# A change to a kernel

A Trainium2 kernel in raw Bass. Each change is traced through the code before it is run; then its result is given, and at the end why.

## The inputs

From the reference program:

~~~python
kernel_name = 'mk_flamingo_gated_d1_seqx_r8_348f5e'
~~~

The reference program's inputs, by name, type and shape:

~~~text
x: float32 [8, 128, 256]
ctx_2048: float32 [8, 128, 256]
g_xattn: float32 [1]
g_ffn: float32 [1]
L0_xattn_ssm_kernel: float32 [16, 256]
L0_xattn_D: float32 [16]
L0_ffn_router_w: float32 [256, 8]
L0_ffn_router_b: float32 [8]
L0_ffn_expert_w: float32 [8, 256, 256]
L0_ffn_expert_b: float32 [8, 256]
L0_ffn_out_w: float32 [256, 256]
L0_ffn_out_b: float32 [256]
~~~

## The kernel

This version passes the check below. Parts that the changes do not touch are left out, as marked.

~~~python
from contextlib import ExitStack
import concourse.bass as bass
from concourse import mybir
F32 = mybir.dt.float32
F32R = mybir.dt.float32r
U32 = mybir.dt.uint32
ALU = mybir.AluOpType
ACT = mybir.ActivationFunctionType
P = 128
HD = 8
HB = HD // 2
EPS = 1e-5
RING = 4
SLOTS = 6
RAW = 4
LOADS = 4
TOEP = ((0, 1), (1, 3), (4, 4), (8, 4), (12, 4))
BY_VECTOR = (0, 13, 18, 23, 28)
FOLDED = (2, 4)
WARM_UP = (12, 1, 6, 1, 5, 5)
SUMS = (16, 18, 19, 21)
ZTS = (27, 29, 30, 31)
ROUTER_SPLIT = 27
X_SCALES, X1_SCALES = 13, 27
ROUTER_REL = 15
WREL = (17, 21, 27)
RAW_SPLITS = (0, 1, 3, 5, 7)
LATE_SUMS = (1, 2, 3, 4)
LATE_ZTS = (10, 10, 12, 12)
LATE_ROUTE = 13
PROJECTION_SPLIT = 6
MIXED = (13, 15, 19, 21, 23, 25, 29)
PROJECTED = 5
def flamingo_kernel(nc, x, ctx_in, g_xattn, g_ffn, ssm_kernel, ssm_d, router_w, router_b, expert_w, expert_b,
                    out_w, out_b, out):
    B, S, L = x.shape
    H = ssm_kernel.shape[0]
    E = expert_w.shape[0]
    C = L // P
    G = 2
    BG = B // G
    CB = C * BG
    ND = HB * HD
    NP = ND + HB
    HX = HD + HB - 1
    BL = B // LOADS
    EP = E // 2
    assert S == P and H * HD == P and L == C * P and C == 2 and E * 4 * L * 4 <= 16 * 2048
    with ExitStack() as stack:
        def sb(name, shape, dt=F32):
            return stack.enter_context(nc.sbuf_tensor(name, shape, dt))
        def sem(name):
            return stack.enter_context(nc.semaphore(name))
        x_t = sb("x_t", [P, B * L])
        ctx_t = sb("ctx_t", [P, B * L])
        q_t = sb("q_t", [P, B * L])
        ctxT_t = sb("ctxT_t", [P, G * H * HX * CB])
        qT_t = sb("qT_t", [P, G * H * HX * CB])
        kv_t = sb("kv_t", [P, SLOTS * CB * NP])
        toep_t = sb("toep_t", [P, H * L])
        zq_t = sb("zq_t", [P, G * CB * HD * P])
        w_hi_t = sb("w_hi_t", [P, C * E * L], F32R)
# ... lines 63 to 72 left out
        obias = sb("obias", [P, L])
        rw_t = sb("rw_t", [P, C * E])
        rwlast = sb("rwlast", [P, E])
        rw_hi = sb("rw_hi", [P, C * E], F32R)
# ... lines 77 to 100 left out
        scratch = nc.dram_tensor("kpad_dram", [H, L + P], F32, kind="Internal").ap()
        xv = x_t[:, :].rearrange("p (b l) -> p b l", b=B)
        cv = ctx_t[:, :].rearrange("p (b l) -> p b l", b=B)
        qv = q_t[:, :].rearrange("p (b l) -> p b l", b=B)
# ... lines 105 to 113 left out
        zT_lo = zT_lo_t[:, :].rearrange("p (b c n) -> p b c n", b=B, c=C)
        raw = ctx_t[:, :].rearrange("p (r c n) -> p r c n", r=RAW, c=C)
        wlast = wlast_t[:, :].rearrange("p (e n) -> p e n", e=E)
        mix = mix_t[:, :].rearrange("p (s n) -> p s n", s=BG)
        taps, kpad = mix_t[0:H, 0:L], mix_t[0:H, L:2 * L + P]
# ... lines 119 to 124 left out
        lgT_sb = qT_t[0:E, 0:BG * P]
        rw = rw_t[:, :].rearrange("p (c n) -> p c n", c=C)
        topiv = topi[:, :].rearrange("p (b e) -> p b e", b=BG)
        tops = top[:, :].rearrange("p (b e) -> p b e", b=BG)
# ... lines 129 to 131 left out
        ring = [stack.enter_context(nc.psum_tensor(f"ring{i}", [P, 512], F32)) for i in range(RING)]
        red = [stack.enter_context(nc.psum_tensor(f"red{i}", [P, 512], F32)) for i in range(2)]
        zbank = stack.enter_context(nc.psum_tensor("zbank", [P, 512], F32))
        obank = stack.enter_context(nc.psum_tensor("obank", [P, 512], F32))
# ... lines 136 to 145 left out
        x_in = [sem(f"x_in{i}") for i in range(LOADS)]
        x_rows_in = [sem(f"x_rows_in{b}") for b in range(B)]
        toeplitz_in = [sem(f"toeplitz_in{i}") for i in range(len(TOEP))]
        router_in = sem("router_in")
        router_bias_in = sem("router_bias_in")
        last_rows_in = sem("last_rows_in")
        weights_in = [sem(f"weights_in{i}") for i in range(E)]
        bias_in = [sem(f"bias_in{i}") for i in range(E)]
# ... lines 154 to 169 left out
        bias_added = sem("bias_added")
        context_transposed = sem("context_transposed")
        queries_transposed = sem("queries_transposed")
        convolved = sem("convolved")
# ... lines 174 to 197 left out
        dve_products_ready = sem("dve_products_ready")
        dve_folded = sem("dve_folded")
        row_stats_ready = sem("row_stats_ready")
        moments_ready = sem("moments_ready")
# ... lines 202 to 210 left out
        tops_copied = sem("tops_copied")
        gap_ready = sem("gap_ready")
        indices_ready = sem("indices_ready")
        gate_pair_ready = sem("gate_pair_ready")
        hits_ready = sem("hits_ready")
        gates_ready = sem("gates_ready")
        mixed_in = sem("mixed_in")
        out_weights_low_ready = sem("out_weights_low_ready")
        mixture_low_ready = sem("mixture_low_ready")
        y_ready = sem("y_ready")
        block = stack.enter_context(nc.Block())
        BLOCKS = [(b, k) for k in range(EP) for b in range(BG)] + [(b, k) for b in range(BG, B) for k in range(EP)]
        def due(schedule, n):
            return [i for i, at in enumerate(schedule) if at == n]
        def added(b, k):
            return 2 * BLOCKS.index((b, k)) + 2
        def rows(src, b0, n):
            return src[b0:b0 + n].rearrange("b s l -> s b l")
        def load(eng, dst, src, done, i):
            eng.dma_start(dst[:, BL * i:BL * (i + 1), :], rows(src, BL * i, BL)).then_inc(done[i], 16)
        def by_channel(src, b):
            return bass.AP(src.tensor, b * S * L, [[L, HD], [HD * L, H], [1, L]])
        def everywhere(src, offset, n):
            return bass.AP(src.tensor, offset, [[0, P], [1, n]])
        def backwards(tensor, width, offset):
            return bass.AP(tensor, offset + P - 1, [[width, P], [P, C], [-1, P]])
        def windows(tensor, g, h):
            return bass.AP(tensor, (g * H + h) * HX * CB, [[G * H * HX * CB, P], [CB, HB], [1, HD * CB]])
        def raw_weights(sp, e):
            if e >= RAW:
                sp.wait_ge(weights_high_ready, e - RAW + 1)
                sp.wait_ge(weights_low_ready, e - RAW + 1)
            sp.dma_start(raw[:, e % RAW], expert_w[e].rearrange("(c p) n -> p c n", c=C)).then_inc(weights_in[e], 16)
        def raw_bias(sp, e):
            sp.wait_ge(weights_in[e], 16)
            sp.dma_start(raw[P - 1:P, e % RAW, 1, :], expert_b[e:e + 1, :]).then_inc(bias_in[e], 16)
        @block.sync
        def _(sp):
            sp.dma_start(taps[:, :], ssm_kernel).then_inc(taps_in, 16)
            sp.dma_start(dcol[:, :], ssm_d.rearrange("(h a) -> h a", a=1)).then_inc(taps_in, 16)
            sp.wait_ge(taps_reversed, 1)
            sp.wait_ge(constants_ready, 1)
            sp.dma_start(scratch, kpad[:, :]).then_inc(scratch_written, 16)
            for i in range(2, LOADS):
                load(sp, cv, ctx_in, context_in, i)
            sp.wait_ge(scratch_written, 16)
            for i, (h, n) in enumerate(TOEP):
                src = bass.AP(scratch.tensor, h * (P + L), [[1, P], [P + L, n], [1, L]])
                sp.dma_start(toep[:, h:h + n, :], src).then_inc(toeplitz_in[i], 16)
            for i in range(2, LOADS):
                load(sp, xn, x, x_in, i)
            for b in range(B):
                sp.dma_start(xv[:, b, :], by_channel(x, b)).then_inc(x_rows_in[b], 16)
            sp.dma_start(wlast, bass.AP(expert_w.tensor, (L - 1) * L,
                                        [[0, P], [L * L, E], [1, L]])).then_inc(last_rows_in, 16)
            sp.dma_start(rw, router_w.rearrange("(c p) n -> p c n", c=C)).then_inc(router_in, 16)
            sp.dma_start(rwlast[:, :], everywhere(router_w, (L - 1) * E, E)).then_inc(router_in, 16)
            sp.dma_start(obias[:, :], everywhere(out_b, 0, L)).then_inc(out_bias_in, 16)
            sp.dma_start(ow, out_w.rearrange("(c p) n -> p c n", c=C)).then_inc(out_weights_in, 16)
            sp.wait_ge(router_in, 32)
            sp.dma_start(rw_t[P - 1:P, E:2 * E], router_b.rearrange("(a n) -> a n", a=1)).then_inc(router_bias_in, 16)
            sp.wait_ge(context_transposed, B // BL)
            for e in range(RAW):
                raw_weights(sp, e)
            for e in range(RAW):
                raw_bias(sp, e)
            raw_weights(sp, RAW)
            for e in range(RAW + 1, E):
                raw_weights(sp, e)
                raw_bias(sp, e - 1)
            raw_bias(sp, E - 1)
            for b in range(B):
                sp.wait_ge(y_ready, b + 1)
                sp.dma_start(by_channel(out, b), xv[:, b, :]).then_inc(results_out, 16)
            sp.wait_ge(results_out, 16 * B)
        def by_vector(n):
            return n in BY_VECTOR
        def products(eng, n, done):
            g, h = divmod(n, H)
            if n % H < 2:
                eng.wait_ge(context_evacuated, 4 * (g + 1))
            if n >= SLOTS:
                eng.wait_ge(convolved, n - SLOTS + 1)
            head = ctxT[:, g, h].rearrange("p i a -> p (i a)")
            dst = kv[:, n % SLOTS].rearrange("p n a -> p (n a)")
            eng.tensor_tensor(dst[:, 0:ND * CB].rearrange("p (d i) -> p d i", d=HB),
                              head[:, 0:HD * CB].unsqueeze(1).to_broadcast([P, HB, HD * CB]), windows(ctxT_t, g, h),
                              ALU.mult)
            eng.tensor_tensor(dst[:, ND * CB:NP * CB], head[:, 0:HB * CB], head[:, HB * CB:HD * CB],
                              ALU.mult).then_inc(done, 1)
        def fold(eng, g, i, done):
            eng.wait_ge(read_out, (g + 1) * H)
            terms = zq[:, g].rearrange("p i n a -> p i (n a)")
            eng.tensor_tensor(terms[:, i], terms[:, i], terms[:, HB + i], ALU.add).then_inc(done, 1)
        @block.gpsimd
        def _(pool):
            def inverse_std(n):
                pool.tensor_tensor(rstd[:, BG * n:BG * (n + 1)], vareps[:, BG * n:BG * (n + 1)], neghalf[:, :],
                                   ALU.pow).then_inc(inverse_std_ready, 1)
            def scales(n):
                own = slice(BG * n, BG * (n + 1))
                pool.wait_ge(squares_ready, BG * n)
                pool.tensor_scalar(vareps[:, own], sumsq[:, own], 1.0 / L, EPS, ALU.mult,
                                   ALU.add).then_inc(variances_ready, 1)
                pool.wait_ge(variances_ready, n)
                inverse_std(n)
                pool.wait_ge(inverse_std_ready, n + 1)
                scale = rstd[:, own]
                if n == 1:
                    pool.wait_ge(tanh_ready, 1)
                    scale = qscale[:, own]
                    pool.tensor_scalar(scale, rstd[:, own], tgains[:, 0:1], None,
                                       ALU.mult).then_inc(late_query_scales_ready, 1)
                    pool.wait_ge(late_query_scales_ready, 1)
                pool.tensor_tensor(shift[:, own], negmean[:, own], scale, ALU.mult).then_inc(shifts_ready, 1)
            def relative(e):
                if e == 0:
                    pool.wait_ge(last_rows_in, 16)
                pool.wait_ge(bias_in[e], 16)
                r = e % RAW
                pool.tensor_tensor(raw[:, r, 0, :], raw[:, r, 0, :], wlast[:, e, :], ALU.subtract)
                pool.tensor_tensor(raw[0:P - 1, r, 1, :], raw[0:P - 1, r, 1, :], wlast[0:P - 1, e, :],
                                   ALU.subtract).then_inc(weights_relative, 1)
            def weights_low(e):
                pool.wait_ge(weights_high_ready, e + 1)
                pool.tensor_tensor(w_lo[:, :, e, :], raw[:, e % RAW], w_hi[:, :, e, :].bitcast(F32),
                                   ALU.subtract).then_inc(weights_low_ready, 1)
            pool.memset(kpad[:, L:L + P], 0.0).then_inc(constants_ready, 1)
            pool.memset(ident[:, :], 0.0).then_inc(zeroed, 1)
            pool.wait_ge(zeroed, 1)
            pool.affine_select(out=ident[:, :], in_=ident[:, :], compare_op=ALU.not_equal, fill=1.0, base=0,
                               pattern=[[-1, P]], channel_multiplier=1).then_inc(identity_ready, 1)
            pool.memset(neghalf[:, :], -0.5).then_inc(zeroed, 1)
            pool.iota(eids[:, :], pattern=[[1, E]], base=0, channel_multiplier=0,
                      allow_small_or_imprecise_dtypes=True).then_inc(constants_ready, 1)
            pool.wait_ge(zeroed, 2)
            for n in range(2 * H):
                if not by_vector(n):
                    products(pool, n, pool_products_ready)
                if n == 1:
                    pool.wait_ge(first_variances_ready, 1)
                    inverse_std(0)
                if n == X_SCALES:
                    scales(1)
                if n == ROUTER_REL:
                    pool.wait_ge(router_bias_in, 16)
                    pool.tensor_tensor(rw[:, 0], rw[:, 0], rwlast[:, :], ALU.subtract)
                    pool.tensor_tensor(rw[0:P - 1, 1], rw[0:P - 1, 1], rwlast[0:P - 1, :],
                                       ALU.subtract).then_inc(router_relative, 1)
                for i in due(WREL, n):
                    relative(i)
                for i in due(WREL, n - 2):
                    weights_low(i)
                if n == ZTS[0] - 1:
                    pool.wait_ge(queries_transposed, LOADS)
                    pool.memset(qv[:, :, L - 1:L], 1.0).then_inc(ones_ready, 1)
                if n == X1_SCALES:
                    scales(2)
            first = len(WREL)
            relative(first)
            relative(first + 1)
            fold(pool, 1, 2, pool_folded)
            weights_low(first)
            fold(pool, 1, 3, pool_folded)
            weights_low(first + 1)
            relative(first + 2)
            weights_low(first + 2)
            scales(3)
            for e in range(first + 3, E):
                relative(e)
                weights_low(e)
            for b in range(B):
                if b == 0:
                    pool.wait_ge(bias_scaled, 1)
                pool.wait_ge(z_ready, b + 1)
                pool.tensor_tensor(xv[:, b, :], xv[:, b, :], obias[:, :], ALU.add).then_inc(bias_added, 1)
        @block.scalar
        def _(act):
            act.preload_act_table(ACT.Gelu_apprx_tanh)
            for i in range(2):
                load(act, cv, ctx_in, context_in, i)
            for i in range(2):
                load(act, xn, x, x_in, i)
            act.dma_start(gains[:, 0:1], everywhere(g_xattn, 0, 1)).then_inc(gains_in, 16)
            act.dma_start(gains[:, 1:2], everywhere(g_ffn, 0, 1)).then_inc(gains_in, 16)
            def evacuate(dst, banks, ready, g, c, done):
                act.wait_ge(ready, (g + 1) * BG // BL)
                src = banks[c][:, :].rearrange("p (h i b) -> p h i b", h=H, i=HD)
                own = dst[:, g, :, :, BG * c:BG * (c + 1)]
                act.activation(own[:, :, 0:HD], src, ACT.Copy).then_inc(done, 1)
                act.activation(own[:, :, HD:HX], src[:, :, 0:HX - HD], ACT.Copy).then_inc(done, 1)
            def statistics(n):
                b, calls = n % B, n - BG
                if n >= B:
                    act.wait_ge(x1_ready, b + 1)
                elif b % BL == 0:
                    act.wait_ge(x_in[b // BL], 16)
                rows = xv if n >= B else xn
                act.activation(junk[:, 0:L], rows[:, b, :], ACT.Identity, scale=-1.0 / L,
                               accum_out=negmean[:, n:n + 1]).then_inc(means_ready, 1)
                act.wait_ge(means_ready, calls + 1)
                if calls:
                    act.wait_ge(squares_ready, calls)
                act.activation(junk[:, L:2 * L], rows[:, b, :], ACT.Square, bias=negmean[:, n:n + 1],
                               accum_out=sumsq[:, n:n + 1]).then_inc(squares_ready, 1)
            def queries(i):
                act.wait_ge(shifts_ready, 1)
                for b in range(BL * i, BL * (i + 1)):
                    act.activation(backwards(q_t, B * L, b * L), xn[:, b, :].rearrange("p (c n) -> p c n", c=C),
                                   ACT.Identity, scale=qscale[:, b:b + 1],
                                   bias=shift[:, b:b + 1]).then_inc(late_queries_ready, 1)
            def split_weights(e):
                act.wait_ge(weights_relative, e + 1)
                act.activation(w_hi[:, :, e, :], raw[:, e % RAW], ACT.Copy).then_inc(weights_high_ready, 1)
            def projection_high():
                act.wait_ge(out_weights_in, 16)
                act.activation(ow_hi_t[:, :], ow_t[:, :], ACT.Copy).then_inc(out_weights_high_ready, 1)
            def normalise(b):
                if b % BG == 0:
                    act.wait_ge(shifts_ready, 2 + b // BG)
                    act.wait_ge(ones_ready, 1)
                act.activation(qv[:, b, 0:L - 1], xv[:, b, 0:L - 1], ACT.Identity, scale=rstd[:, B + b:B + b + 1],
                               bias=shift[:, B + b:B + b + 1]).then_inc(z_ready, 1)
            def z_high(b):
                act.wait_ge(zT_ready, b + 1)
                act.activation(zT_hi[:, b].rearrange("p c n -> p (c n)"), zbanks[b % 2][:, 0:L],
                               ACT.Copy).then_inc(z_high_ready, 1)
            def route(g):
                act.wait_ge(logits_ready, g + 1)
                act.activation(lgT_sb[:, :], red[0][0:E, :], ACT.Copy).then_inc(logits_evacuated, 1)
            def half_gains():
                act.wait_ge(tanh_ready, 1)
                act.activation(halfg[:, 0:1], tgains[:, 1:2], ACT.Copy, scale=0.5).then_inc(half_gains_ready, 1)
                act.activation(halfg[:, 1:2], tgains[:, 1:2], ACT.Copy, scale=-0.5).then_inc(half_gains_ready, 1)
            def scale_bias():
                act.wait_ge(out_bias_in, 16)
                act.activation(obias[:, :], obias[:, :], ACT.Identity, scale=tgains[:, 1:2]).then_inc(bias_scaled, 1)
            def route_gates(g):
                act.wait_ge(gap_ready, g + 1)
                act.activation(tgap[:, :], gap[:, :], ACT.Tanh, scale=0.5).then_inc(gap_tanh_ready, 1)
                act.wait_ge(gap_tanh_ready, g + 1)
                act.wait_ge(half_gains_ready, 2)
                if g:
                    act.wait_ge(gates_ready, g)
                for k in range(2):
                    act.activation(gate2[:, BG * k:BG * (k + 1)], tgap[:, :], ACT.Identity, scale=halfg[:, k:k + 1],
                                   bias=halfg[:, 0:1]).then_inc(gate_pair_ready, 1)
            def activate(n):
                for e, m in ((0, 1), (1, 1)) if n == len(BLOCKS) - 1 else ((0, 2),):
                    act.wait_ge(experts_ready, n + e + 1)
                    y = ring[(n + e) % RING][:, 0:L * m]
                    act.activation(y, y, ACT.Gelu_apprx_tanh).then_inc(gelu_ready, 1)
            def mixed(b):
                act.wait_ge(mixture_transposed, b + 1)
                if b >= 2:
                    act.wait_ge(projected, b - 1)
                act.activation(mixT_hi[:, b % 2], obank[:, 0:C * P], ACT.Copy).then_inc(mixture_high_ready, 1)
            for c in range(C):
                evacuate(ctxT, red, context_transposed, 0, c, context_evacuated)
            act.wait_ge(gains_in, 32)
            act.activation(tgains[:, :], gains[:, :], ACT.Tanh).then_inc(tanh_ready, 1)
            half_gains()
            for c in range(C):
                evacuate(ctxT, red, context_transposed, 1, c, context_evacuated)
            evacuate(qT, (zbank, obank), queries_transposed, 0, 0, act_queries_evacuated)
            for b in range(BG, B):
                statistics(b)
            for i in range(2, LOADS):
                queries(i)
            for c in range(C):
                evacuate(qT, (zbank, obank), queries_transposed, 1, c, act_queries_evacuated)
            split_weights(0)
            split_weights(1)
            statistics(B)
            statistics(B + 1)
            split_weights(2)
            statistics(B + 2)
            statistics(B + 3)
            normalise(0)
            normalise(1)
            for b in range(BG):
                z_high(b)
                if b + 2 < BG:
                    normalise(b + 2)
            route(0)
            scale_bias()
            projection_high()
            for j, (b, k) in enumerate(BLOCKS):
                activate(j)
                for i in due(LATE_SUMS[1:], j):
                    statistics(B + BG + i + 1)
                for i in due(RAW_SPLITS, j):
                    split_weights(len(WREL) + i)
                if j == 1:
                    route_gates(0)
                    statistics(B + BG)
                if j == LATE_ZTS[0] - 2:
                    normalise(BG)
                    normalise(BG + 1)
                if j == LATE_ZTS[0] - 1:
                    normalise(BG + 2)
                    normalise(BG + 3)
                for i in due(LATE_ZTS, j):
                    z_high(BG + i)
                if j == LATE_ROUTE:
                    route(1)
                if j == LATE_ROUTE + 2:
                    route_gates(1)
                for i in due(MIXED, j):
                    mixed(i)
            act.wait_ge(mixture_transposed, B)
            act.activation(last_mixT[:, 0:P], obank[:, 0:P], ACT.Copy).then_inc(mixture_high_ready, 1)
        @block.tensor
        def _(pe):
            pe.wait_ge(identity_ready, 1)
            def warm_up(n, bank):
                for _ in range(n):
                    pe.transpose(bank[:, 0:P], ident[:, :], ident[:, :])
            def transposed(src, banks, produced, i):
                for c in range(C):
                    for b in range(BL * i, BL * (i + 1)):
                        last = pe.transpose(banks[c][:, :].rearrange("p (n b) -> p n b", b=BG)[:, :, b % BG],
                                            src[:, b, P * c:P * (c + 1)], ident[:, :])
                last.then_inc(produced, 1)
            def context(i):
                pe.wait_ge(context_in[i], 16)
                if i >= 2:
                    pe.wait_ge(context_evacuated, 4)
                transposed(cv, red, context_transposed, i)
            def queries(i):
                if i < 2:
                    pe.wait_ge(first_queries_ready, BL * (i + 1))
                else:
                    pe.wait_ge(late_queries_ready, BL * (i - 1))
                if i >= 2:
                    pe.wait_ge(act_queries_evacuated, 2)
                    pe.wait_ge(dve_queries_evacuated, 2)
                transposed(qv, (zbank, obank), queries_transposed, i)
            def ring_free(n):
                last = n - RING
                if last >= 2 * H:
                    pe.wait_ge(mixed_in, 2 * (last - 2 * H + 1))
                elif last >= 0:
                    pe.wait_ge(read_out, last + 1)
            def convolve(n):
                g, h = divmod(n, H)
                for i, (first, _) in enumerate(TOEP):
                    if n == first:
                        pe.wait_ge(toeplitz_in[i], 16)
                if by_vector(n):
                    pe.wait_ge(dve_products_ready, BY_VECTOR.index(n) + 1)
                else:
                    pe.wait_ge(pool_products_ready, n + 1 - sum(by_vector(m) for m in range(n)))
                ring_free(n)
                y = ring[n % RING][:, 0:NP * CB].rearrange("p (n a) -> p n a", a=CB)
                src = kv[:, n % SLOTS]
                first, second = slice(0, BG), slice(BG, CB)
                within, past = toep[:, h, P:2 * P], toep[:, h, 0:P]
                pe.matmul(y[:, :, first], within, src[:, :, first], start=True, stop=True)
                pe.matmul(y[:, :, second], past, src[:, :, first], start=True, stop=False)
                pe.matmul(y[:, :, second], within, src[:, :, second], start=False, stop=True).then_inc(convolved, 1)
            def sum_channels(b):
                g = b // BG
                if b % BG == 0:
                    pe.wait_ge(read_out, (g + 1) * H)
                if b >= 2:
                    pe.wait_ge(x1_ready, b - 1)
                if b == BG:
                    pe.wait_ge(logits_evacuated, 1)
                if b == BG + 1:
                    pe.wait_ge(indices_ready, 1)
                pe.wait_ge(dve_folded, (2, 4)[g])
                if g:
                    pe.wait_ge(pool_folded, 2)
                slots = [i for i in range(HD) if not HB <= i < HB + FOLDED[g]]
                for c in range(C):
                    for i in slots:
                        last = pe.matmul(red[b % 2][:, P * c:P * (c + 1)], zq[:, g, i, :, BG * c + b % BG], ident[:, :],
                                         is_transpose=True, start=(i == 0), stop=(i == slots[-1]))
                last.then_inc(summed, 1)
            def z_transposed(b):
                pe.wait_ge(z_ready, b + 1)
                if b >= 2:
                    pe.wait_ge(z_low_ready, b - 1)
                if b == BG:
                    pe.wait_ge(gates_ready, 1)
                for c in range(C):
                    last = pe.transpose(zbanks[b % 2][:, P * c:P * (c + 1)], qv[:, b, P * c:P * (c + 1)], ident[:, :])
                last.then_inc(zT_ready, 1)
            def route_logits(g):
                pe.wait_ge(router_split_ready, 2)
                pe.wait_ge(z_low_ready, BG * (g + 1))
                pe.wait_ge(x1_ready, BG * (g + 1))
                own = slice(BG * g, BG * (g + 1))
                for c in range(C):
                    for n, (w, z) in enumerate(((rw_hi, zT_hi), (rw_hi, zT_lo), (rw_lo, zT_hi))):
                        last = pe.matmul(red[0][0:E, :], w[:, E * c:E * (c + 1)], z[:, own, c, :],
                                         start=(c == 0 and n == 0), stop=(c == C - 1 and n == 2))
                last.then_inc(logits_ready, 1)
            def route_rows(g):
                pe.wait_ge(logits_evacuated, g + 1)
                for b in range(BG):
                    last = pe.transpose(red[1][:, E * b:E * (b + 1)], lgT_sb[:, P * b:P * (b + 1)], ident[0:E, 0:E])
                last.then_inc(logit_rows_ready, 1)
            def experts(n, b, k):
                ring_free(2 * H + n)
                h = ring[n % RING]
                if b == 0:
                    pe.wait_ge(weights_low_ready, 2 * k + 2)
                for e, m in ((0, 1), (1, 1)) if n == len(BLOCKS) - 1 else ((0, 2),):
                    if e:
                        h = ring[(n + 1) % RING]
# ... lines 623 to 632 left out
            def mix_transposed(b):
                pe.wait_ge(mixed_in, added(b, EP - 1))
                if b:
                    pe.wait_ge(mixture_low_ready, b)
                else:
                    pe.wait_ge(act_queries_evacuated, LOADS - 1)
                for c in range(C):
                    last = pe.transpose(obank[:, P * c:P * (c + 1)], mix[:, b % BG, P * c:P * (c + 1)], ident[:, :])
                last.then_inc(mixture_transposed, 1)
            def last_mixture():
                pe.wait_ge(mixture_low_ready, B - 1)
                for c in range(C):
                    pe.wait_ge(mixed_in, 2 * len(BLOCKS) + c)
                    pe.transpose((obank, red[1])[c][:, 0:P], mix[:, (B - 1) % BG, P * c:P * (c + 1)],
                                 ident[:, :]).then_inc(mixture_transposed, 1)
                pe.wait_ge(y_ready, B - 1)
                pe.wait_ge(mixture_high_ready, B)
                pe.matmul(zbank[:, 0:L], last_mixT[:, 0:P], ow[:, 0, :], start=True, stop=False)
                pe.wait_ge(mixture_low_ready, B)
                pe.matmul(zbank[:, 0:L], last_mixT[:, P:2 * P], ow[:, 1, :], start=False,
                          stop=True).then_inc(projected, 1)
# ... lines 654 to 670 left out
            for n in range(2 * H):
# ... lines 672 to 677 left out
                if n == 15:
                    queries(3)
                for i in due(SUMS, n):
                    sum_channels(i)
                for i in due(ZTS, n):
                    z_transposed(i)
            route_logits(0)
            for j, (b, k) in enumerate(BLOCKS):
                experts(j, b, k)
                for i in due(LATE_SUMS, j):
                    sum_channels(BG + i)
                for i in due(LATE_ZTS, j):
                    z_transposed(BG + i)
                if j == 0:
# ... lines 692 to 694 left out
                if j == LATE_ROUTE + 1:
                    route_rows(1)
                for i in due(MIXED, j - PROJECTED):
                    project(i)
                for i in due(MIXED, j):
                    mix_transposed(i)
            project(B - 2)
# ... lines 702 to 704 left out
        def _(dve):
            def statistics(b):
                dve.bn_stats(stats[:, 6 * b:6 * (b + 1)], xn[:, b, :]).then_inc(row_stats_ready, 1)
                dve.wait_ge(row_stats_ready, b + 1)
                dve.bn_aggr(mvv[:, b, :], stats[:, 6 * b:6 * (b + 1)]).then_inc(moments_ready, 1)
            def query_scales():
                dve.wait_ge(inverse_std_ready, 1)
                dve.wait_ge(tanh_ready, 1)
                dve.tensor_scalar(qscale[:, 0:BG], rstd[:, 0:BG], tgains[:, 0:1], None,
                                  ALU.mult).then_inc(first_query_scales_ready, 1)
            def evacuate_queries():
                dve.wait_ge(queries_transposed, 2)
                src = obank[:, :].rearrange("p (h i b) -> p h i b", h=H, i=HD)
                own = qT[:, 0, :, :, BG:CB]
                dve.tensor_copy(own[:, :, 0:HD], src).then_inc(dve_queries_evacuated, 1)
                dve.tensor_copy(own[:, :, HD:HX], src[:, :, 0:HX - HD]).then_inc(dve_queries_evacuated, 1)
            def queries(i):
                dve.wait_ge(first_query_scales_ready, 1)
                for b in range(BL * i, BL * (i + 1)):
                    dve.tensor_scalar(backwards(q_t, B * L, b * L), xn[:, b, :].rearrange("p (c n) -> p c n", c=C),
                                      mvv[:, b, 0:1], qscale[:, b:b + 1], ALU.subtract,
                                      ALU.mult).then_inc(first_queries_ready, 1)
            def query_products(n):
                g, h = divmod(n, H)
                if h == 0:
                    dve.wait_ge(act_queries_evacuated, 4 * g + 2)
                    dve.wait_ge(dve_queries_evacuated, 2)
                dve.wait_ge(convolved, n + 1)
                y = ring[n % RING][:, 0:NP * CB]
                pairs = y[:, 0:ND * CB].rearrange("p (d i a) -> p d i a", d=HB, i=HD)
                far = y[:, ND * CB:NP * CB].rearrange("p (i a) -> p i a", i=HB)
                q = qT[:, g, h]
                def terms(first, outer, inner, count):
                    at = (g * HD * P + h + first) * CB
                    return bass.AP(zq_t, at, [[G * CB * HD * P, P], *outer, [inner * CB, count], [1, CB]])
                dve.tensor_tensor(terms(HB * P, [[P * CB, HB]], H, HD), pairs,
                                  windows(qT_t, g, h).rearrange("p d (i a) -> p d i a", i=HD), ALU.mult)
                dve.tensor_tensor(terms(H, [[(P + H) * CB, HB - 1]], H, HD), pairs[:, 1:HB],
                                  q[:, 0:HD].unsqueeze(1).to_broadcast([P, HB - 1, HD, CB]), ALU.mult)
                dve.tensor_tensor(terms(0, [], P + H, HB), far, q[:, HB:HD], ALU.mult)
                dve.tensor_tensor(terms((HB - 1) * P + HB * H, [], H, HB), far, q[:, 0:HB],
                                  ALU.mult).then_inc(read_out, 1)
            def residual(b):
                dve.wait_ge(summed, b + 1)
                dve.wait_ge(x_rows_in[b], 16)
                row = xv[:, b, :].rearrange("p (c n) -> p c n", c=C)
                dve.tensor_tensor(row, backwards(red[b % 2], 512, 0), row, ALU.add).then_inc(x1_ready, 1)
            def z_low(b):
                dve.wait_ge(z_high_ready, b + 1)
                dve.tensor_tensor(zT_lo[:, b].rearrange("p c n -> p (c n)"), zbanks[b % 2][:, 0:L],
                                  zT_hi[:, b].rearrange("p c n -> p (c n)").bitcast(F32),
                                  ALU.subtract).then_inc(z_low_ready, 1)
            def projection_low():
                dve.wait_ge(out_weights_high_ready, 1)
                dve.tensor_tensor(ow_lo_t[:, :], ow_t[:, :], ow_hi_t[:, :].bitcast(F32),
                                  ALU.subtract).then_inc(out_weights_low_ready, 1)
            def mix_low(b):
                dve.wait_ge(mixture_high_ready, b + 1)
                dve.tensor_tensor(mixT_lo[:, b % 2], obank[:, 0:C * P], mixT_hi[:, b % 2].bitcast(F32),
                                  ALU.subtract).then_inc(mixture_low_ready, 1)
            def router_split():
                dve.wait_ge(router_relative, 1)
                dve.tensor_copy(rw_hi[:, :], rw_t[:, :]).then_inc(router_split_ready, 1)
                dve.wait_ge(router_split_ready, 1)
                dve.tensor_tensor(rw_lo[:, :], rw_t[:, :], rw_hi[:, :].bitcast(F32),
                                  ALU.subtract).then_inc(router_split_ready, 1)
            def choose(g):
                dve.wait_ge(logit_rows_ready, g + 1)
                for b in range(BG):
                    dve.max(topv[:, b, :], lgv[:, b, :]).then_inc(tops_ready, 1)
                dve.wait_ge(tops_ready, BG * (g + 1))
                dve.tensor_copy(tops, topv).then_inc(tops_copied, 1)
                dve.wait_ge(tops_copied, g + 1)
                if g:
                    dve.wait_ge(gap_tanh_ready, g)
                dve.tensor_tensor(gap[:, :], topv[:, :, 0], tops[:, :, 1], ALU.subtract).then_inc(gap_ready, 1)
                for b in range(BG):
                    last = dve.max_index(topiv[:, b, :], tops[:, b, :], lgv[:, b, :])
                last.then_inc(indices_ready, 1)
                dve.wait_ge(indices_ready, 3 * g + 1)
                dve.tensor_copy(topfv.rearrange("p k b -> p b k"), topiv[:, :, 0:2]).then_inc(indices_ready, 1)
                dve.wait_ge(indices_ready, 3 * g + 2)
                dve.tensor_tensor(hitv, eids[:, :].unsqueeze(1).unsqueeze(1).to_broadcast([P, 2, BG, E]),
                                  topfv.unsqueeze(3).to_broadcast([P, 2, BG, E]),
                                  ALU.is_equal).then_inc(indices_ready, 1)
            def weigh(g):
                dve.wait_ge(gate_pair_ready, 2 * g + 2)
                dve.wait_ge(indices_ready, 3 * g + 3)
                for k, weighed in enumerate((hitv[:, 0], lesser)):
                    dve.tensor_tensor(weighed, hitv[:, k],
                                      gate2[:, BG * k:BG * (k + 1)].unsqueeze(2).to_broadcast([P, BG, E]),
                                      ALU.mult).then_inc(hits_ready, 1)
                dve.wait_ge(hits_ready, 2 * g + 2)
                dve.tensor_tensor(gates[:, BG * g:BG * (g + 1), :], hitv[:, 0], lesser,
                                  ALU.add).then_inc(gates_ready, 1)
            def accumulate(n, b, k):
                dve.wait_ge(gelu_ready, n + 1)
                if k == 0 and b % BG == 0:
                    dve.wait_ge(gates_ready, b // BG + 1)
                if k == 0 and b >= BG:
                    dve.wait_ge(mixture_transposed, b - BG + 1)
                acc = mix[:, b % BG, :]
                for e in range(2):
                    gate = gates[:, b, 2 * k + e:2 * k + e + 1]
                    if n == len(BLOCKS) - 1 and e == 1:
                        dve.wait_ge(gelu_ready, n + 2)
                        dve.wait_ge(mixed_in, 2 * n + 1)
                        for c in range(C):
                            half = acc[:, P * c:P * (c + 1)]
                            dve.scalar_tensor_tensor(out=half, in0=ring[(n + 1) % RING][:, P * c:P * (c + 1)],
                                                     scalar=gate, in1=half, op0=ALU.mult, op1=ALU.add).then_inc(mixed_in, 1)
                    elif k == 0 and e == 0:
                        dve.tensor_scalar(acc, ring[n % RING][:, 0:L], gate, None, ALU.mult).then_inc(mixed_in, 1)
                    else:
                        dve.wait_ge(mixed_in, 2 * n + 1 if e else added(b, k - 1))
                        dve.scalar_tensor_tensor(out=acc, in0=ring[n % RING][:, L * e:L * (e + 1)], scalar=gate,
                                                 in1=acc, op0=ALU.mult, op1=ALU.add).then_inc(mixed_in, 1)
            def finish(b):
                dve.wait_ge(projected, b + 1)
                dve.wait_ge(bias_added, b + 1)
                dve.tensor_tensor(xv[:, b, :], zbank[:, 0:L], xv[:, b, :], ALU.add).then_inc(y_ready, 1)
            dve.wait_ge(taps_in, 32)
            dve.tensor_copy(kpad[:, 0:L - 1], bass.AP(mix_t, L - 1, [[BG * L, H], [-1, L - 1]]))
            dve.tensor_tensor(kpad[:, L - 1:L], taps[:, 0:1], dcol[:, :], ALU.add).then_inc(taps_reversed, 1)
            for b in range(BG):
                if b % BL == 0:
                    dve.wait_ge(x_in[b // BL], 16)
                statistics(b)
            dve.wait_ge(moments_ready, BG)
            dve.tensor_scalar(vareps[:, 0:BG], mvv[:, :, 1], EPS, None, ALU.add).then_inc(first_variances_ready, 1)
            products(dve, 0, dve_products_ready)
            query_scales()
            queries(0)
            queries(1)
            evacuate_queries()
            for n in range(2 * H):
                if by_vector(n + 3):
                    products(dve, n + 3, dve_products_ready)
                query_products(n)
                if n == H - 1:
                    for i in range(FOLDED[0]):
                        fold(dve, 0, i, dve_folded)
                if n == ROUTER_SPLIT:
                    router_split()
                for i in due(SUMS, n - 1):
                    residual(i)
                for i in due(ZTS, n):
                    z_low(i)
            for i in range(2):
                fold(dve, 1, i, dve_folded)
            choose(0)
            weigh(0)
            for j, (b, k) in enumerate(BLOCKS):
                if j == LATE_SUMS[0]:
                    residual(BG)
                if j == PROJECTION_SPLIT:
                    projection_low()
                for i in due(LATE_SUMS[1:], j):
                    residual(BG + i + 1)
                for i in due(LATE_ZTS, j):
                    z_low(BG + i)
                accumulate(j, b, k)
                if j == LATE_ROUTE + 1:
                    choose(1)
                if j == LATE_ROUTE + 2:
                    weigh(1)
                for i in due(MIXED, j - PROJECTED):
                    finish(i)
                for i in due(MIXED, j):
                    mix_low(i)
            finish(B - 2)
            dve.wait_ge(mixture_transposed, B + 1)
            dve.tensor_copy(last_mixT[:, P:2 * P], red[1][:, 0:P]).then_inc(mixture_low_ready, 1)
            finish(B - 1)
_INS = ["x", "ctx_2048", "g_xattn", "g_ffn", "L0_xattn_ssm_kernel", "L0_xattn_D", "L0_ffn_router_w", "L0_ffn_router_b",
        "L0_ffn_expert_w", "L0_ffn_expert_b", "L0_ffn_out_w", "L0_ffn_out_b"]
def kernel(**inputs):
    import numpy as _np
    import concourse.bacc as _bacc
    from concourse import mybir as _mybir
    from concourse.bass_utils import run_bass_kernel_spmd as _run
    nc = _bacc.Bacc("TRN2", target_bir_lowering=False, num_devices=1)
    arrays, args = {}, []
    for name in _INS:
        a = _np.ascontiguousarray(inputs[name])
        arrays[f"in_{name}"] = a
        args.append(nc.dram_tensor(f"in_{name}", a.shape, _mybir.dt.from_np(a.dtype), kind="ExternalInput").ap())
    shape = inputs["x"].shape
    args.append(nc.dram_tensor("out_0", shape, _mybir.dt.float32, kind="ExternalOutput").ap())
    flamingo_kernel(nc, *args)
    r = _run(nc, [arrays], core_ids=[0])
    return r.results[0]["out_0"]
~~~

## The check

Each version is built for the chip and then run in the instruction-level simulator with its race detector on. The run must end, and the outputs must be finite and agree with the reference within bounds. A version can fail by a data race, a semaphore race, a deadlock, NaN or inf, wrong values, a read of memory that it has not written, or a refusal by the build. The simulator fills memory that was never written with NaN and refuses most reads of bytes that still belong to an earlier tile. The race detector takes semaphore waits and drains, with what follows from them, as order. Queue order serves between TensorE's matmuls and transposes, except in the row-tile case below; on another engine it does not order a compute instruction's write after an earlier compute instruction's read, whatever the distance. It also counts as data races, when nothing orders them, two engines on one PSUM bank and 32-partition quadrant, reads included; two matmuls from different row tiles of one tiling mode into one bank and quadrant; and two Pool instructions in which different Q7 cores both read or both write the same 16 partitions, the cores being counted from each operand's start partition. A wait on an engine's compute instruction covers its earlier compute instructions. Most reads of SBUF or PSUM bytes last written under another tensor's name are refused, padding included.

## Change 1, to the kernel above

~~~diff
--- before.py
+++ after.py
@@ -15,18 +15,19 @@
 RAW = 4
 LOADS = 4
 TOEP = ((0, 1), (1, 3), (4, 4), (8, 4), (12, 4))
-BY_VECTOR = (0, 13, 18, 23, 28)
-FOLDED = (2, 4)
+BY_VECTOR = (0, 4, 7, 10, 13, 16, 19, 22, 25, 28)
+FOLDED = (0, 4)
 WARM_UP = (12, 1, 6, 1, 5, 5)
-SUMS = (16, 18, 19, 21)
-ZTS = (27, 29, 30, 31)
-ROUTER_SPLIT = 27
-X_SCALES, X1_SCALES = 13, 27
+SUMS = (18, 20, 22, 24)
+ZTS = (31, 31, 31, 31)
+ROUTER_SPLIT = 21
+X_SCALES, X1_SCALES = 12, 31
 ROUTER_REL = 15
-WREL = (17, 21, 27)
-RAW_SPLITS = (0, 1, 3, 5, 7)
-LATE_SUMS = (1, 2, 3, 4)
-LATE_ZTS = (10, 10, 12, 12)
+WREL = (13, 17, 21)
+EARLY = 3
+RAW_SPLITS = (0, 1, 3, 7, 8)
+LATE_SUMS = (3, 4, 5, 6)
+LATE_ZTS = (11, 11, 12, 12)
 LATE_ROUTE = 13
 PROJECTION_SPLIT = 6
 MIXED = (13, 15, 19, 21, 23, 25, 29)
@@ -241,6 +242,9 @@
                 sp.wait_ge(weights_high_ready, e - RAW + 1)
                 sp.wait_ge(weights_low_ready, e - RAW + 1)
             sp.dma_start(raw[:, e % RAW], expert_w[e].rearrange("(c p) n -> p c n", c=C)).then_inc(weights_in[e], 16)
+        def last_rows(sp, e, n):
+            src = bass.AP(expert_w.tensor, e * L * L + (L - 1) * L, [[0, P], [L * L, n], [1, L]])
+            sp.dma_start(wlast[:, e:e + n, :], src).then_inc(last_rows_in, 16)
         def raw_bias(sp, e):
             sp.wait_ge(weights_in[e], 16)
             sp.dma_start(raw[P - 1:P, e % RAW, 1, :], expert_b[e:e + 1, :]).then_inc(bias_in[e], 16)
@@ -259,23 +263,25 @@
                 sp.dma_start(toep[:, h:h + n, :], src).then_inc(toeplitz_in[i], 16)
             for i in range(2, LOADS):
                 load(sp, xn, x, x_in, i)
-            for b in range(B):
-                sp.dma_start(xv[:, b, :], by_channel(x, b)).then_inc(x_rows_in[b], 16)
-            sp.dma_start(wlast, bass.AP(expert_w.tensor, (L - 1) * L,
-                                        [[0, P], [L * L, E], [1, L]])).then_inc(last_rows_in, 16)
+            last_rows(sp, 0, EARLY)
             sp.dma_start(rw, router_w.rearrange("(c p) n -> p c n", c=C)).then_inc(router_in, 16)
             sp.dma_start(rwlast[:, :], everywhere(router_w, (L - 1) * E, E)).then_inc(router_in, 16)
+            sp.wait_ge(context_transposed, B // BL)
+            for e in range(EARLY):
+                raw_weights(sp, e)
+            sp.wait_ge(router_in, 32)
+            sp.dma_start(rw_t[P - 1:P, E:2 * E], router_b.rearrange("(a n) -> a n", a=1)).then_inc(router_bias_in, 16)
+            for e in range(EARLY):
+                raw_bias(sp, e)
+            for b in range(BG):
+                sp.dma_start(xv[:, b, :], by_channel(x, b)).then_inc(x_rows_in[b], 16)
+            last_rows(sp, EARLY, E - EARLY)
             sp.dma_start(obias[:, :], everywhere(out_b, 0, L)).then_inc(out_bias_in, 16)
             sp.dma_start(ow, out_w.rearrange("(c p) n -> p c n", c=C)).then_inc(out_weights_in, 16)
-            sp.wait_ge(router_in, 32)
-            sp.dma_start(rw_t[P - 1:P, E:2 * E], router_b.rearrange("(a n) -> a n", a=1)).then_inc(router_bias_in, 16)
-            sp.wait_ge(context_transposed, B // BL)
-            for e in range(RAW):
-                raw_weights(sp, e)
-            for e in range(RAW):
-                raw_bias(sp, e)
-            raw_weights(sp, RAW)
-            for e in range(RAW + 1, E):
+            raw_weights(sp, EARLY)
+            for b in range(BG, B):
+                sp.dma_start(xv[:, b, :], by_channel(x, b)).then_inc(x_rows_in[b], 16)
+            for e in range(EARLY + 1, E):
                 raw_weights(sp, e)
                 raw_bias(sp, e - 1)
             raw_bias(sp, E - 1)
@@ -324,8 +330,7 @@
                     pool.wait_ge(late_query_scales_ready, 1)
                 pool.tensor_tensor(shift[:, own], negmean[:, own], scale, ALU.mult).then_inc(shifts_ready, 1)
             def relative(e):
-                if e == 0:
-                    pool.wait_ge(last_rows_in, 16)
+                pool.wait_ge(last_rows_in, 16 if e < EARLY else 32)
                 pool.wait_ge(bias_in[e], 16)
                 r = e % RAW
                 pool.tensor_tensor(raw[:, r, 0, :], raw[:, r, 0, :], wlast[:, e, :], ALU.subtract)
@@ -359,7 +364,7 @@
                                        ALU.subtract).then_inc(router_relative, 1)
                 for i in due(WREL, n):
                     relative(i)
-                for i in due(WREL, n - 2):
+                for i in due(WREL, n - 4):
                     weights_low(i)
                 if n == ZTS[0] - 1:
                     pool.wait_ge(queries_transposed, LOADS)
@@ -375,9 +380,10 @@
             weights_low(first + 1)
             relative(first + 2)
             weights_low(first + 2)
+            for e in range(first + 3, E):
+                relative(e)
             scales(3)
             for e in range(first + 3, E):
-                relative(e)
                 weights_low(e)
             for b in range(B):
                 if b == 0:
@@ -477,13 +483,13 @@
                 statistics(b)
             for i in range(2, LOADS):
                 queries(i)
+            split_weights(0)
             for c in range(C):
                 evacuate(qT, (zbank, obank), queries_transposed, 1, c, act_queries_evacuated)
-            split_weights(0)
             split_weights(1)
+            split_weights(2)
             statistics(B)
             statistics(B + 1)
-            split_weights(2)
             statistics(B + 2)
             statistics(B + 3)
             normalise(0)
@@ -497,13 +503,12 @@
             projection_high()
             for j, (b, k) in enumerate(BLOCKS):
                 activate(j)
-                for i in due(LATE_SUMS[1:], j):
-                    statistics(B + BG + i + 1)
+                for i in due(LATE_SUMS, j - 1):
+                    statistics(B + BG + i)
                 for i in due(RAW_SPLITS, j):
                     split_weights(len(WREL) + i)
                 if j == 1:
                     route_gates(0)
-                    statistics(B + BG)
                 if j == LATE_ZTS[0] - 2:
                     normalise(BG)
                     normalise(BG + 1)
@@ -579,8 +584,8 @@
                     pe.wait_ge(logits_evacuated, 1)
                 if b == BG + 1:
                     pe.wait_ge(indices_ready, 1)
-                pe.wait_ge(dve_folded, (2, 4)[g])
                 if g:
+                    pe.wait_ge(dve_folded, 2)
                     pe.wait_ge(pool_folded, 2)
                 slots = [i for i in range(HD) if not HB <= i < HB + FOLDED[g]]
                 for c in range(C):
@@ -841,26 +846,21 @@
                 if by_vector(n + 3):
                     products(dve, n + 3, dve_products_ready)
                 query_products(n)
-                if n == H - 1:
-                    for i in range(FOLDED[0]):
-                        fold(dve, 0, i, dve_folded)
                 if n == ROUTER_SPLIT:
                     router_split()
                 for i in due(SUMS, n - 1):
                     residual(i)
                 for i in due(ZTS, n):
                     z_low(i)
-            for i in range(2):
-                fold(dve, 1, i, dve_folded)
+            fold(dve, 1, 0, dve_folded)
             choose(0)
             weigh(0)
+            fold(dve, 1, 1, dve_folded)
             for j, (b, k) in enumerate(BLOCKS):
-                if j == LATE_SUMS[0]:
-                    residual(BG)
                 if j == PROJECTION_SPLIT:
                     projection_low()
-                for i in due(LATE_SUMS[1:], j):
-                    residual(BG + i + 1)
+                for i in due(LATE_SUMS, j - 1):
+                    residual(BG + i)
                 for i in due(LATE_ZTS, j):
                     z_low(BG + i)
                 accumulate(j, b, k)
~~~

### Trace

1. Hunks in order.
 - Constants: BY_VECTOR, FOLDED, SUMS, ZTS, WREL, LATE_* schedules; new EARLY = 3.
 - `last_rows`: writes `wlast[:, e:e+n]`, increments `last_rows_in` by 16 per call.
 - SP body: `last_rows` called twice; router, raw weight, bias and `xv` row DMAs reordered.
 - `relative`: waits `last_rows_in` at 16 for e < 3, otherwise 32.
 - Pool: `weights_low` lags by 4 trips instead of 2; `relative(6)` and `relative(7)` go before `scales(3)`.
 - Act: `split_weights(0)` before the second qT evacuation, split 2 before `statistics(B)`; late statistics at j-1.
 - PE: `dve_folded` waited at 2 and only for g = 1.
 - DVE: group 0 folds removed, `fold(dve, 1, 1)` after `weigh(0)`, residuals rescheduled.

2. Sizes: the assert and layout give H=16, L=256, and the code is consistent with B=8, BG=4, E=8, BL=2, CB=8, with 32 BLOCKS. Products: BY_VECTOR has ten entries. DVE issues product 0, then n+3 at trips n=1,4,...,25. Product 4 has no slot wait; product 10 waits `convolved` 5, which frees slot 4; product 28 waits 23. PE waits `BY_VECTOR.index(n) + 1`, or the Pool count: n=5 gives 6-2=4, the fourth Pool product (1,2,3,5). Does product 16 by DVE read unfilled `ctxT` of group 1? `n % H < 2` makes it wait `context_evacuated` 8. At trip n DVE needs `convolved` n-2, and convolution n-3 needs `read_out` n-6, already given. This part holds.

3. Folding: with FOLDED[0]=0, group 0 slots are all of 0..7, starting at i=0 and stopping at 7, and `read_out` 16 covers the writes of `zq[:, 0]`. For group 1 the slots are 0..3. The two DVE folds take `dve_folded` to 2 and the two Pool folds take `pool_folded` to 2, matching the waits. `fold(dve, 1, 1)` sits behind `weigh(0)`, which needs Act's `route_gates(0)` at j=1. PE wants it only at j=3, and the logit rows come from the j=0 region, so no cycle forms.

4. Group 0 sums run on PE at 18,20,22,24 and residuals on DVE at 19,21,23,25. `sum_channels(2)` waits `x1_ready` 1, given at trip 19; `sum_channels(3)` waits 2, given at 21. `x_rows_in[0..3]` are issued after waits on `context_transposed` 4, `router_in` 32 and early `weights_in`, none of which depends on residuals. Z transposes all at 31: `scales(2)` at Pool trip 31 waits `squares_ready` 8, which Act reaches through `x1_ready` 4. `z_transposed(2)` waits `z_low_ready` 1, supplied by DVE after `query_products(31)`. This closes.

5. Raw weights in four slots. SP issues 0,1,2, biases 0,1,2, weight 3, then in the loop weight 4 (high ≥ 1, low ≥ 1) and bias 3, weight 5 (2,2) and bias 4, weight 6 (3,3) and bias 5, weight 7 (4,4) and biases 6, 7. Pool gives relatives at 13,17,21 and lows at 17,21,25. Low 0 waits split 0, which follows Act's `queries(3)`. Low 1 waits split 1, after the qT evacuation that needs PE's `queries(3)` at 15. Low 2 waits split 2, which needs relative 2 at 21. All reachable.

6. The tail: could `relative(7)` before `scales(3)` block? Weight 7 needs low 4, given by `weights_low(3)` after split 3 at j=0, so no. `scales(3)` waits `squares_ready` 12, reached when Act does `statistics(15)` at j=7, from the residual at DVE j=7 and the sum at PE j=6. Low 6 and 7 need splits at j=7 and 8, and `experts(12)` wants low 8, as far as the printed part of experts shows. `experts(8)` wants 6: split 5 at j=3. `normalise(4)` at j=9 has `shifts_ready` 3. Z transposes at 11,11,12,12: `z_transposed(6)` needs `z_low_ready` 5, given at DVE j=11. No deadlock.

7. Banks: `sum_channels(4)` into `red[0]` waits `logits_evacuated` 1 and `x1_ready` 3; `sum_channels(5)` into `red[1]` waits `indices_ready` 1 and `x1_ready` 4. The bank readers are covered. `router_split` at 21 waits `router_relative`, given at Pool trip 15.

8. Moved `split_weights(0)` writes `w_hi` after Act reads `xn` in `queries(3)`. The storage of `xn` is in left-out lines, so an overlap cannot be decided here and is not claimed.

9. `last_rows_in`. The first DMA, `last_rows(sp, 0, EARLY)`, writes rows 0..2 and adds 16. The second, `last_rows(sp, EARLY, E - EARLY)`, writes rows 3..7 and adds 16 to the same semaphore. Pool waits `16 if e < EARLY else 32`. Can the second's increments meet the wait for 16? Between the two, SP waits `context_transposed` 4, `router_in` 32 and `weights_in[0..2]` 16. None is incremented by the first DMA, and no instruction on SP waits `last_rows_in`. Nor does SP wait for Pool's `relative(0)`, `relative(1)` or `relative(2)`: `weights_relative` is not read by SP, and the waits on high and low begin with weight 4, after the second DMA's issue.

10. Does the shared SP queue help? The Trainium skill's DMA page says completion is not FIFO per issuing engine. Two DMAs in flight on one semaphore can fill each other's count, so 16 can be reached with the first not fully landed. At trips 13, 17 and 21 the count may therefore contain increments of either DMA. The wait for 32 in `relative(3)` is sound, being the full total.

11. Does other code close it? `router_in`, `taps_in` and `gains_in` have two DMAs each, but are waited only at 32. Partially waited streams such as `x_in`, `weights_in` and `bias_in` have one semaphore per DMA. The case of `last_rows_in` differs from all of these, and no line orders the second increment after the wait for 16.

12. Weighing: products, folding, weight slots and late schedules close without a deadlock. What remains is the wait at 16 on `last_rows_in`, structurally ambiguous on every schedule because the second DMA is issued without regard to it. A stale read of `wlast` would be its consequence, but the ambiguity of the wait itself comes first. A semaphore race is expected. Residual doubt concerns the `xn` storage and whether the detector regards the first DMA as long finished.

Verdict before the run: it fails with a semaphore race (chance of passing: 13 in 100).

### Result

The version passed the check.

## Why change 1 passed

A near version deadlocked:

~~~text
DeadlockException: Deadlock detected!
simulate(): machine quiescent with 36 timeline(s) still parked — deadlock:
  core 0 I-1021: parked on SemWait { wait: SyncWait { sync_type: semaphore, id: 206, ant_name: Some("mixed_in"), wait_mode: sem_ge_imm, wait_value: Some(14), wait_reg: None }, receive_overhead_ns: 29 }
  core 0 I-117: parked on SemWait { wait: SyncWait { sync_type: semaphore, id: 209, ant_name: Some("y_ready"), wait_mode: sem_ge_imm, wait_value: Some(1), wait_reg: None }, receive_overhead_ns: 0 }
[cut]
~~~

From that version to this one:

~~~diff
--- before.py
+++ after.py
@@ -16,5 +16,5 @@
 LOADS = 4
 TOEP = ((0, 1), (1, 3), (4, 4), (8, 4), (12, 4))
-BY_VECTOR = (0, 9, 14, 19, 24)
+BY_VECTOR = (0, 4, 7, 10, 13, 16, 19, 22, 25, 28)
 FOLDED = (0, 4)
 WARM_UP = (12, 1, 6, 1, 5, 5)
@@ -26,5 +26,5 @@
 WREL = (13, 17, 21)
 EARLY = 3
-RAW_SPLITS = (0, 1, 3, 5, 7)
+RAW_SPLITS = (0, 1, 3, 7, 8)
 LATE_SUMS = (3, 4, 5, 6)
 LATE_ZTS = (11, 11, 12, 12)
@@ -381,7 +381,8 @@
             relative(first + 2)
             weights_low(first + 2)
+            for e in range(first + 3, E):
+                relative(e)
             scales(3)
             for e in range(first + 3, E):
-                relative(e)
                 weights_low(e)
             for b in range(B):
~~~

The easiest place to break is the loop between Pool's `scales(3)` and Act's late splits. `scales(3)` waits `squares_ready` 12, reached by `statistics(15)`, which Act issues at j = 7.

In the near version `relative(6)` stood after `scales(3)`, and `RAW_SPLITS` put `split_weights(6)` at j = 5, waiting `weights_relative` 7. Act therefore stopped before j = 7, and Pool never got its twelfth square.

The message fits. Act has done `activate(5)`, so DVE reaches `mixed_in` 12. PE's `experts(10)` needs 14, which is likely the parked wait, though the message names no engine. `y_ready` 1 is SP's wait before the first output.

Here `for e in range(first + 3, E): relative(e)` stands before `scales(3)`, so `weights_relative` reaches 8 without the late squares. Independently, `RAW_SPLITS = (0, 1, 3, 7, 8)` places split 6 at j = 7, where the statistics are issued before it. By the code either edit opens the cycle; neither was run alone.

`relative(7)` does not close a new cycle: weight 7 needs high and low 4, and `weights_low(3)` precedes it. The rule, from the code, is that engines issue in order, so a wait must not stand ahead of what feeds it.

On a chip. No chip run of this version is shown, and a pass in the simulator leaves that open.

The trace in hindsight. Steps 10, 11 and 12 went wrong. Step 9 says truly that no instruction on SP waits `last_rows_in`, but step 10 concludes that 16 can be reached with the first DMA not fully landed, and step 11 finds no other code that closes this. The `sp.wait_ge(router_in, 32)` that step 9 lists was not tested for what it implies.

By the Trainium skill's DMA page, each engine's semaphore increment lands only after every earlier write from that engine, across queues. The `rwlast` DMA follows `last_rows(sp, 0, EARLY)`. Both have 128 as slowest dimension on each side, so k = 16 by that page. `router_in` 32 therefore means all sixteen engines have also posted the first increment, before the second `last_rows` is issued. The page's warning concerns a later DMA on fewer engines, or two in flight together. That the detector reasons the same way is likely, not shown.

Step 6 reached "No deadlock" correctly, but of the moved relatives it asked only whether `relative(7)` blocks. It never asked what Act's splits ahead of `statistics(15)` wait for.

To carry over. When two DMAs share a semaphore with a partial wait, check whether a full wait on a later DMA of the same queue as the first, using the same sixteen engines, stands before the second is issued. When a Pool wait or an Act split moves, list what each engine must issue before the awaited increment.
